# A change to a kernel

A Trainium2 kernel in raw Bass. Each change is traced through the code before it is run; then its result is given, and at the end why.

## The inputs

From the reference program:

~~~python
kernel_name = 'mk_seq_postln_d2_jaxref_r8_128fe3'
~~~

The reference program's inputs, by name, type and shape:

~~~text
L0_attn_x: float32 [16, 256, 128]
L0_attn_Wqkv: float32 [128, 384]
L0_attn_Wproj: float32 [128, 128]
L0_attn_bproj: float32 [128]
L0_attn_q_scale: float32 [8]
L0_attn_k_scale: float32 [8]
L0_ffn_gate_w: float32 [16, 128]
L0_ffn_w1: float32 [16, 128, 512]
L0_ffn_w2: float32 [16, 512, 128]
L1_attn_Wq: float32 [128, 128]
L1_attn_Wk: float32 [128, 128]
L1_attn_Wv: float32 [128, 1024]
L1_attn_Wo: float32 [1024, 128]
L1_ffn_cn_w1: float32 [128, 128]
L1_ffn_cn_b1: float32 [128]
L1_ffn_cn_w2: float32 [128, 64]
L1_ffn_cn_b2: float32 [64]
L1_ffn_cn_w3: float32 [64, 32]
L1_ffn_cn_b3: float32 [32]
L1_ffn_cn_w4: float32 [32, 1]
L1_ffn_cn_b4: float32 [1]
L1_ffn_gc_w1: float32 [128, 64]
L1_ffn_gc_b1: float32 [64]
L1_ffn_gc_w2: float32 [64, 32]
L1_ffn_gc_b2: float32 [32]
L1_ffn_gc_w3: float32 [32, 1]
L1_ffn_gc_b3: float32 [1]
L1_ffn_adaptive_range: float32 [1]
~~~

## The kernel

This version passes the check below. Parts that the changes do not touch are left out, as marked.

~~~python
from contextlib import ExitStack
import concourse.bass as bass
from concourse import mybir
FP32 = mybir.dt.float32
BF16 = mybir.dt.bfloat16
I32 = mybir.dt.int32
U32 = mybir.dt.uint32
ALU = mybir.AluOpType
ACT = mybir.ActivationFunctionType
AX = mybir.AxisListType
P = 128
B, N, C = 16, 256, 128
NB = N // P
T = B * N
H, HD = 16, 8
DV = 64
PAIRS = H // 2
QUADS = H // 4
EPS_LN = 1e-5
EPS_RMS = 1e-8
SCALE = HD ** -0.5
E, FF = 16, 512
CAP = int(1.25 * T / E)
CAP += CAP % 2
SLOTS = E * CAP
FC = FF // P
class Steps:
    def __init__(self, eng, sem, per_batch):
        self.eng, self.sem, self.per_batch = eng, sem, per_batch
    def batch(self, b):
        self.base, self.n = b * self.per_batch, 0
        return self
    def did(self, ins):
        ins.then_inc(self.sem, 1)
        self.n += 1
    def wait(self):
        self.eng.wait_ge(self.sem, self.base + self.n)
    def end(self):
        assert self.n == self.per_batch, (self.n, self.per_batch)
def at_least(eng, sem, value):
    if not isinstance(value, int) or value > 0:
        eng.wait_ge(sem, value)
def wait_apart(eng, k, *waits):
    waits = [(sem, value if isinstance(value, int) else eng.compute_val(value)) for sem, value in waits]
    eng.wait_ge(k["constants_set"], 1)
    for sem, value in waits:
        at_least(eng, sem, value)
def pipelined(eng, step, ahead, behind, total=B, unroll=2, first=0):
    lo, hi = max(behind, first), total - ahead
    hi -= (hi - lo) % unroll
    for b in range(-ahead, lo):
        step(b, b // unroll, b % unroll)
    with eng.Fori(0, (hi - lo) // unroll) as turn:
        for b in range(lo, lo + unroll):
            step(turn * unroll + b, turn + b // unroll, b % unroll)
    for b in range(hi, total + behind):
        step(b, b // unroll, b % unroll)
def real(b):
    return not isinstance(b, int) or 0 <= b < B
def unrolled(step, ahead, behind):
    for b in range(-ahead, B + behind):
        step(b, b // 2, b % 2)
# ... lines 63 to 66 left out
P_RING = 4
X2_RING = 8
def load_slots(eng, part, parts, q_ring, k_ring, loaded, queries=True, keys=True):
    for slot, (of_q, of_k) in enumerate(zip(Q_PARTS, K_PARTS)):
        if queries and of_q == part:
            eng.dma_start(q_ring[slot:P:8, :, :], parts[:, part, 0:N]).then_inc(loaded, 16)
# ... lines 73 to 149 stand in the diff
    VW = 2 * HD
    VQ = 8 * VW + VW
    G2 = NB * H * 2
    VG = C + E
    def v_first(j):
        return VQ * j - VW * (j % 2)
    with ExitStack() as ctx:
        sb = lambda name, shape, dt: ctx.enter_context(nc.sbuf_tensor("l0_" + name, shape, dt))
        pb = lambda name, shape, dt: ctx.enter_context(nc.psum_tensor("l0_" + name, shape, dt))
        sem = lambda name: ctx.enter_context(nc.semaphore("l0_" + name))
        two = range(2)
        w_qkv = sb("w_qkv", [P, 3 * C], FP32)
        w_val = sb("w_val", [P, VG], FP32)
        w_proj = sb("w_proj", [P, VG], FP32)
        b_col = sb("b_col", [P, 1], FP32)
        gate_bias = sb("gate_bias", [P, E], FP32)
        b_proj = sb("b_proj", [P, C], FP32)
        xin = [sb(f"xin{i}", [P, NB, C], FP32) for i in two]
# ... lines 168 to 176 left out
        rest = sb("rest", [P, 2 * N], FP32)
        q_ring, k_ring = k["q_ring"], k["k_ring"]
        vpad = [sb(f"vpad{i}", [P, NB, QUADS * VQ], FP32) for i in two]
        probs = [sb(f"probs{i}", [P, SC], FP32) for i in range(RING)]
# ... lines 181 to 193 left out
        below = k["x3"][:, 0:T // P * E // C, :].rearrange("p a b -> p (a b)").rearrange("p (n e) -> p n e", e=E)
        cand = sb("cand", [P, NB, E], FP32)
        first = sb("first", [P, NB], FP32)
# ... lines 197 to 200 left out
        above = sb("above", [P, T // P], FP32)
        apart = sb("apart", [P, NB], FP32)
        moved = sb("moved", [P, NB], FP32)
        esum = sb("esum", [P, T // P], FP32)
        prob = sb("prob", [P, T // P], FP32)
# ... lines 206 to 209 left out
        ps_b = pb("ps_b", [P, 512], FP32)
        w_qkv_in, w_in, cleared, w_val_set = (sem(n) for n in ("w_qkv_in", "w_in", "cleared", "w_val_set"))
        v_ones, weight_step = sem("v_ones"), sem("weight_step")
        x_in, xr_in = [sem(f"x_in{i}") for i in two], [sem(f"xr_in{i}") for i in two]
        xT_ps, xT_sb, qk_ps, sq_sb, v_ps, v_sb = (sem(n) for n in ("xT_ps", "xT_sb", "qk_ps", "sq_sb", "v_ps", "v_sb"))
        norm_step, qkT_ps, hi_sb = (sem(n) for n in ("norm_step", "qkT_ps", "hi_sb"))
        split_step, lo_sb = sem("split_step"), sem("lo_sb")
        stacks_in = [sem(f"stacks_in{i}") for i in range(RINGS)]
        scores_ps, probs_sb, pv_done, o_out = (sem(n) for n in ("scores_ps", "probs_sb", "pv_done", "o_out"))
# ... lines 219 to 226 stand in the diff
        CONTEXT_AT = 1
        STATS = 1 + 2 * NB
        V_OUT = NB
        W_IN = 16 * (2 + 2 * 4)
        ring_full = lambda b: (b // RINGS + 1) * 16 * SLOT_LOADS
        def rows(dram, b):
# ... lines 233 to 258 stand in the diff
                        sp.wait_ge(cleared, 2 * RINGS)
                    else:
                        sp.wait_ge(scores_ps, (b + 3 - RINGS) * CHUNKS)
                    sp.wait_ge(hi_sb, b + 3)
                    load_slots(sp, 0, parts[p], q_ring[i], k_ring[i], stacks_in[i])
                    sp.wait_ge(split_step, (b + 3) * SPLIT)
                    load_slots(sp, 1, parts[p], q_ring[i], k_ring[i], stacks_in[i])
                    sp.wait_ge(lo_sb, b + 3)
                    load_slots(sp, 2, parts[p], q_ring[i], k_ring[i], stacks_in[i])
# ... lines 268 to 280 stand in the diff
                if c == 0:
                    pe.wait_ge(stacks_in[i], ring_full(b))
                at_least(pe, probs_sb, b * CHUNKS + c - 1)
                for e in two:
# ... lines 285 to 289 left out
            def context(b, p, c):
                j, kb = divmod(c, NB)
                t, u = divmod(j, 2)
# ... lines 293 to 298 left out
                for g in range(4):
                    f = v_first(j) + 32 * g
                    last = pe.matmul(ps_o[32 * g:32 * g + 32, t * N:(t + 1) * N], vpad[p][:, kb, f:f + 32],
                                     probs[c % RING][:, g * N:(g + 1) * N],
                                     start=u == 0 and kb == 0, stop=u == 1 and kb == NB - 1)
                last.then_inc(pv_done, 1)
            def step(b, hb, p):
                o = 1 - p
                for c in range(CHUNKS):
                    if c < CHUNKS - 1 and real(b):
                        scores(b, p, c + 1)
                    if c == 6 and real(b + 2):
                        pe.wait_ge(norm_step, (b + 3) * NORM)
                        for n in range(2 * NB):
                            s, j = divmod(n, NB)
                            last = pe.transpose(ps_a[0][:, n * P:(n + 1) * P], qkn[p][:, j, s * C:(s + 1) * C], ident[:, :])
                        last.then_inc(qkT_ps, 1)
                    if c == 0 and real(b + 2):
                        pe.wait_ge(x_in[p], (hb + 2) * 16)
                        if real(b + 1):
                            pe.wait_ge(split_step, (b + 1) * SPLIT + 1)
                        for j in range(NB):
                            last = pe.transpose(ps_a[0][:, j * P:(j + 1) * P], xin[p][:, j, :], ident[:, :])
                        last.then_inc(xT_ps, 1)
                    if c == 0 and real(b - 1):
                        context(b - 1, o, CHUNKS - 1)
                    if c == 0 and real(b + 2):
# ... lines 326 to 337 stand in the diff
                            pe.matmul(ps_b[:, E:2 * E], attT[:, P:2 * P], k["gate_T"][:, :], start=True, stop=True)\
                              .then_inc(fold_ps, 1)
                    if c == CONTEXT_AT and real(b - 1):
                        pe.wait_ge(o_out, b)
                        if b == 1:
                            pe.wait_ge(fold_sb, 4)
                        at_least(pe, rank_step, (b - 2) * RANK + 2)
                        for q in range(NB):
                            for t in range(2):
                                last = pe.transpose(ps_b[:, (2 * q + t) * P:(2 * q + t + 1) * P],
                                                    o_sb[:, t * N + q * P:t * N + (q + 1) * P], ident[:, :])
# ... lines 349 to 351 left out
                    if c == CONTEXT_AT + 1 and real(b - 1):
                        pe.wait_ge(att_step, b * ATT)
                        for j in range(NB):
                            last = pe.transpose(ps_b[:, j * P:(j + 1) * P], att[:, j * C:(j + 1) * C], ident[:, :])
                        last.then_inc(attT_ps, 1)
                    if c == CONTEXT_AT + 2 and real(b - 1):
                        pe.wait_ge(attT_sb, b)
                        for j in range(NB):
                            last = pe.matmul(ps_b[:, j * VG:(j + 1) * VG], attT[:, j * P:(j + 1) * P], w_proj[:, :],
# ... lines 361 to 371 left out
                    if c == CHUNKS - 1 and real(b - 1):
                        pe.wait_ge(gate_step, b * GATE)
                        at = lambda n: ps_b[:, NB * VG + n * E:NB * VG + (n + 1) * E]
                        pe.matmul(at(0), k["tri_bf"][:, :], hot_bf[:, 0, :], start=True, stop=True)
                        pe.matmul(at(1), k["ones_bf"][:, :], hot_bf[:, 0, :], start=True, stop=False)
                        pe.matmul(at(1), k["tri_bf"][:, :], hot_bf[:, 1, :], start=False, stop=True)
                        pe.matmul(at(2), k["ones_bf"][:, :], hot_bf[:, 0, :], start=True, stop=False)
                        pe.matmul(at(2), k["ones_bf"][:, :], hot_bf[:, 1, :], start=False, stop=True)\
                          .then_inc(rank_ps, 1)
# ... lines 381 to 396 stand in the diff
                o = 1 - p
                for c in range(CHUNKS):
                    if c == 0 and real(b + 2):
                        act.wait_ge(xT_ps, b + 3)
# ... lines 401 to 406 left out
                    if c == 1 and real(b + 2):
# ... lines 408 to 412 left out
                        if b == -2:
                            act.wait_ge(w_in, W_IN)
                            act.activation(attT[:, P:2 * P], k["zeros"][:, 0:P], ACT.Identity, bias=b_col[:, :]).then_inc(fold_sb, 1)
                            act.wait_ge(fold_ps, 1)
                            act.activation(attT[:, 0:P], ps_b[:, 0:P], ACT.Copy).then_inc(fold_sb, 1)
                            act.wait_ge(fold_ps, 2)
                            act.activation(w_proj[:, C:VG], ps_b[:, 0:E], ACT.Copy).then_inc(fold_sb, 1)
                            act.activation(gate_bias[:, :], ps_b[:, E:2 * E], ACT.Copy).then_inc(fold_sb, 1)
                    if c == CONTEXT_AT + 1 and real(b - 1):
                        act.wait_ge(attT_ps, b)
                        at_least(act, proj_ps, b - 1)
                        act.activation(attT[:, :], ps_b[:, 0:N], ACT.Copy).then_inc(attT_sb, 1)
# ... lines 425 to 433 left out
                    if c == CHUNKS - 1 and real(b + 1):
# ... lines 435 to 438 left out
                        for j in range(NB):
                            dst = vpad[o][:, j, :].rearrange("p (q g w) -> p q g w", q=QUADS, w=VW)
                            act.activation(dst[:, :, 0:8:2, 0:HD],
                                           ps_a[1][:, j * VG:j * VG + C].rearrange("p (q g w) -> p q g w", q=QUADS, w=HD),
# ... lines 443 to 445 left out
                                       ps_a[1][:, 0:NB * VG].rearrange("p (j c) -> p j c", c=VG)[:, :, C:VG],
                                       ACT.Copy).then_inc(of_x_in, 1)
            unrolled(step, 2, 1)
            act.wait_ge(weight_step, 1)
# ... lines 450 to 457 stand in the diff
            dve.tensor_copy(w_val[:, C:VG], k["gate_T"][:, :]).then_inc(w_val_set, 1)
            before, dump = k["slots_before"], k["dump"]
            norm, split, attn = Steps(dve, norm_step, NORM), Steps(dve, split_step, SPLIT), Steps(dve, att_step, ATT)
            ln, gate, route = Steps(dve, ln_step, LN), Steps(dve, gate_step, GATE), Steps(dve, rank_step, RANK)
            over = lambda a, n: a.unsqueeze(2).broadcast_to([P, a.shape[1], n])
            each = lambda a: a.unsqueeze(1).broadcast_to([P, NB, a.shape[1]])
            def roots(b):
                s = norm
                s.wait()
                s.did(dve.tensor_scalar(nr_y[:, :].bitcast(I32), ms[:, :].bitcast(I32), -0.5, GUESS, ALU.mult, ALU.add))
# ... lines 468 to 472 left out
                s.did(dve.scalar_tensor_tensor(nr_y[:, :], nr_t[:, :], -3.0, nr_y[:, :], ALU.add, ALU.mult))
# ... lines 474 to 479 left out
                s.did(dve.scalar_tensor_tensor(nr_t[:, :], nr_t[:, :], -40.0 / 3.0, nr_t[:, :], ALU.add, ALU.mult))
                s.wait()
                s.did(dve.scalar_tensor_tensor(rms[:, :], nr_t[:, :], 80.0, rms[:, :], ALU.add, ALU.mult))
            def over_rms(b):
                s = norm
                s.wait()
                s.did(dve.tensor_scalar(rms[:, :], rms[:, :], -3.0 / 256.0 * HD ** -0.5, EPS_RMS, ALU.mult, ALU.add))
# ... lines 487 to 501 left out
                    s.did(dve.tensor_tensor(kn, kn, k["qks"][:, :].unsqueeze(1).unsqueeze(3).broadcast_to([P, 2, HD, H // 2]),
                                            ALU.mult))
# ... lines 504 to 517 left out
                s.did(dve.scalar_tensor_tensor(cand[:, :, :], here, 0.0, each(k["backwards"][:, :]), ALU.is_ge, ALU.mult))
# ... lines 519 to 560 left out
            def step(b, hb, p):
# ... lines 562 to 588 left out
                if real(b + 2):
# ... lines 590 to 594 left out
                    s.did(dve.tensor_copy(parts[p][:, 1, :], rest[:, :]))
# ... lines 596 to 617 left out
                    s.end()
                if real(b - 1) and not real(b):
                    ranks(b - 1)
                    routes(b - 1, (b - 1) // 2, o)
            unrolled(step, 2, 1)
# ... lines 623 to 628 stand in the diff
                pool.memset(vpad[i][:, :, :], 0.0).then_inc(v_ones, 1)
            pool.wait_ge(v_ones, 2)
            for i in two:
                ones = vpad[i][:, :, :].rearrange("p j (q g w) -> p (j q) g w", q=QUADS, w=VW)[:, :, 0:8:2, HD]
                pool.memset(ones, 1.0).then_inc(v_ones, 1)
            def step(b, hb, p):
                o = 1 - p
                if real(b):
                    if b == 0:
                        pool.wait_ge(w_in, W_IN)
                    pool.wait_ge(xr_in[p], (hb + 1) * 16)
# ... lines 640 to 645 stand in the diff
                    pool.tensor_tensor(rstd[:, (b - 1) * NB:b * NB], veps[:, :], k["minus_half"][:, 0:NB], ALU.pow).then_inc(pow_step, 1)
                if real(b + 2):
                    pool.wait_ge(split_step, (b + 3) * SPLIT)
                    pool.tensor_tensor(parts[p][:, 2, :], rest[:, :], parts[p][:, 1, :], ALU.subtract).then_inc(lo_sb, 1)
                if real(b + 1):
                    if b == -1:
                        pool.wait_ge(fold_sb, 4)
                    pool.wait_ge(of_x_in, b + 2)
                    pool.tensor_tensor(of_x[(b + 1) % 4][:, :, :], of_x[(b + 1) % 4][:, :, :],
                                       gate_bias[:, :].unsqueeze(1).broadcast_to([P, NB, E]), ALU.add).then_inc(of_x_set, 1)
                if real(b - 1):
                    if b == 1:
                        pool.wait_ge(disp_zero, 16 * (SLOTS // (5 * P)))
                    pool.wait_ge(ln_step, b * LN)
                    pool.wait_ge(rank_step, b * RANK)
                    for j in range(NB):
                        pool.indirect_dma_start(out=disp_d, out_offset=bass.IndirectOffsetOnAxis(ap=sidx[o][:, j:j + 1], axis=0),
                                                in_=x1[o][:, j, :], in_offset=None).then_inc(sent[o], 16)
            unrolled(step, 2, 1)
            for i in two:
                pool.wait_ge(sent[i], 16 * NB * B // 2)
# ... lines 667 to 680 left out
def load_second_layer(pool, k, a, cleared, loaded):
    load = lambda dst, src: pool.dma_start(dst, src).then_inc(loaded, 16)
    column, repeated = (lambda v: v.unsqueeze(1)), (lambda v: v[None, :].broadcast_to([P, 1]))
    (w1, w2, w3, w4), (b1, b2, b3, b4) = k["cn_w"], k["cn_b"]
# ... lines 685 to 694 left out
    for u, half in enumerate(a["L1_attn_Wo"].rearrange("(u i d) c -> u d i c", u=2, d=DV)):
# ... lines 696 to 713 left out
    pool.wait_ge(loaded, 16 * (8 + 2 * 2 + 2 * 4 + 8))
    pool.wait_ge(cleared, 3 + QUADS)
def experts(nc, k, a, disp_d, eout_d):
    TILES = [(t, min(P, CAP - t)) for t in range(0, CAP, P)]
    FULL = CAP // P
    with ExitStack() as ctx:
        sb = lambda name, shape, dt: ctx.enter_context(nc.sbuf_tensor("ex_" + name, shape, dt))
        pb = lambda name, shape, dt: ctx.enter_context(nc.psum_tensor("ex_" + name, shape, dt))
        sem = lambda name: ctx.enter_context(nc.semaphore("ex_" + name))
        two = range(2)
# ... lines 724 to 733 left out
        block = ctx.enter_context(nc.Block())
        w1_sb, w2_sb, w_in = k["w1"], k["w2"], k["w_in"]
        W = len(w1_sb)
        w1, w2 = a["L0_ffn_w1"], a["L0_ffn_w2"]
# ... lines 738 to 748 left out
        def _(sp):
            def step(e, he, q):
                p = q % 2
                if real(e + 3):
                    wait_apart(sp, k, (xeT_ps, e + 2))
                    for dram, sbuf in tiles(disp_d, e + 3, xe[1 - p]):
                        sp.dma_start(sbuf, dram).then_inc(xe_in[1 - p], 16)
                if real(e):
                    wait_apart(sp, k, (y_sb, (e + 1) * len(ye_parts)))
                    for dram, sbuf in tiles(eout_d, e, ye[p]):
                        sp.dma_start(dram, sbuf).then_inc(ye_out[p], 16)
                if real(e) and real(e + W):
                    wait_apart(sp, k, (y_ps, e + 1))
                    sp.dma_start(w1_sb[q][:, :], expert(w1, e + W)).then_inc(w_in[q], 16)
                    sp.dma_start(w2_sb[q][:, :, :], expert(w2, e + W).rearrange("(f p) c -> p f c", p=P)).then_inc(w_in[q], 16)
            pipelined(sp, step, 3, 0, E, W)
            for i in two:
                sp.wait_ge(ye_out[i], LOADS * E // 2)
        @block.tensor
        def _(pe):
            def step(e, he, q):
                p, o = q % 2, 1 - q % 2
                half = lambda d: (he * W + q + d) // 2 if isinstance(he, int) else he * (W // 2) + (q + d) // 2
                if real(e + 1):
                    qn = (q + 1) % W
                    pe.wait_ge(w_in[qn], ((he + (q + 1) // W) + 1) * 32)
                    pe.wait_ge(xeT_sb, e + 2)
                    for f in range(FC):
                        if f % 2 == 0:
                            at_least(pe, h_sb, (e + 1) * 2 - 1 + f // 2)
                        last = pe.matmul(ps_h[f // 2][:, f % 2, 0:CAP], w1_sb[qn][:, f * P:(f + 1) * P], xeT[o][:, :],
                                         start=True, stop=True)
                        if f % 2:
                            last.then_inc(h_ps, 1)
                if real(e + 2):
                    pe.wait_ge(xe_in[p], (half(2) + 1) * LOADS)
                    at_least(pe, xeT_sb, e + 2)
                    for t, n in TILES:
                        last = pe.transpose(ps_x[:, t:t + n], xe[p][0:n, t // P, :], k["ident"][0:n, 0:n])
                    last.then_inc(xeT_ps, 1)
                if real(e):
                    pe.wait_ge(h_sb, (e + 1) * 2)
                    at_least(pe, y_sb, (e - 1) * len(ye_parts))
                    for t, n in TILES:
                        for f in range(FC):
                            last = pe.matmul(ps_y[p][0:n, t // P * C:(t // P + 1) * C], hT[p][:, f, t:t + n],
                                             w2_sb[q][:, f, :], start=f == 0, stop=f == FC - 1)
                    last.then_inc(y_ps, 1)
            pipelined(pe, step, 2, 0, E, W, first=2)
        @block.scalar
        def _(act):
            def step(e, he, q):
                o = 1 - q % 2
                if real(e + 1):
                    for i in two:
                        act.wait_ge(h_ps, (e + 1) * 2 + i + 1)
                        at_least(act, y_ps, e)
                        act.activation(hT[o][:, 2 * i:2 * i + 2, :], ps_h[i][:, :, 0:CAP], ACT.Gelu_apprx_tanh).then_inc(h_sb, 1)
            pipelined(act, step, 2, 0, E, W, first=1)
        @block.gpsimd
        def _(pool):
            load_second_layer(pool, k, a, cleared, later_in)
            for ring in k["k_ring"]:
                for row in (63, 127):
                    pool.dma_start(ring[row:row + 1, :, :], k["ones_bf"][0:H // 2 * N // P, :]).then_inc(rows_set, 16)
            pool.wait_ge(rows_set, 2 * RINGS * 16)
        @block.vector
        def _(dve):
            def step(e, he, q):
                p = q % 2
                half = lambda d: (he * W + q + d) // 2 if isinstance(he, int) else he * (W // 2) + (q + d) // 2
                if real(e + 2):
                    dve.wait_ge(xeT_ps, e + 3)
                    at_least(dve, h_ps, (e + 1) * 2)
                    dve.tensor_copy(xeT[p][:, :], ps_x[:, 0:CAP]).then_inc(xeT_sb, 1)
                if real(e):
                    dve.wait_ge(y_ps, e + 1)
                    at_least(dve, ye_out[p], LOADS * half(0))
                    for r, c in ye_parts:
                        dve.tensor_copy(ye[p][r, c, :], ps_y[p][r, c.start * C:c.stop * C].rearrange("p (t c) -> p t c", c=C))\
                           .then_inc(y_sb, 1)
            pipelined(dve, step, 2, 0, E, W, first=2)
def second_layer(nc, k, rden_d, x1_d, eout_d, out):
    PRE = 8
    CYCLES, HALVES, GROUPS, GB = 3, 2, 4, 4
# ... lines 834 to 837 left out
    BATCHES = HB // NB
    F2, F3 = C // 2, C // 4
    Q = C // 4
    with ExitStack() as ctx:
        sb = lambda name, shape, dt: ctx.enter_context(nc.sbuf_tensor("l1_" + name, shape, dt))
        pb = lambda name, shape, dt: ctx.enter_context(nc.psum_tensor("l1_" + name, shape, dt))
        sem = lambda name: ctx.enter_context(nc.semaphore("l1_" + name))
        two = range(2)
# ... lines 846 to 858 left out
        rest = sb("rest", [P, 2 * N], FP32)
# ... lines 860 to 864 left out
        all_probs = sb("probs", [P, P_RING, 2, 2 * N], FP32)
        probs = [all_probs[:, i, :, :] for i in range(P_RING)]
# ... lines 867 to 870 left out
        table_in = sb("table_in", [P, 1], FP32)
# ... lines 872 to 880 left out
        xT_ps, xT_sb, qk_ps, hi_sb, split_step, lo_sb = (sem(n) for n in ("xT_ps", "xT_sb", "qk_ps", "hi_sb", "split_step", "lo_sb"))
# ... lines 882 to 892 left out
        (w1, w2, w3, w4), (b1, b2, b3, b4) = k["cn_w"], k["cn_b"]
# ... lines 894 to 906 left out
        base = sb("base", [P, HALVES, BATCHES], FP32)
        crossed = sb("crossed", [P, 2, ALL], FP32)
        straight = sb("straight", [P, 2, ALL], FP32)
        both, squares = sb("both", [P, 2, HB], FP32), sb("squares", [P, 2, HB], FP32)
# ... lines 911 to 930 left out
        at = {pair: i for i, pair in enumerate(order)}
# ... lines 932 to 934 left out
        block = ctx.enter_context(nc.Block())
# ... lines 936 to 938 left out
        def rows(dram, b):
            return dram[b * N:(b + 1) * N, :].rearrange("(j p) c -> p j c", p=P)
# ... lines 941 to 943 left out
        def _(sp):
# ... lines 945 to 950 left out
            def load_x1(b):
                at_least(sp, x2_step, (b - 2) * X2 + NB)
                sp.dma_start(xa[b % 2][:, :, :], rows(x1_d, b)).then_inc(xa_in[b % 2], 16)
# ... lines 954 to 968 left out
            def step(b):
                if real(b - 1):
# ... lines 971 to 975 left out
                    for u in two:
                        sp.dma_start(rrep[u * DV:(u + 1) * DV, :, :, :],
                                     src[u, :, 0:QUADS, :].unsqueeze(0).broadcast_to([DV, 2, QUADS, N])).then_inc(rrep_in, 16)
# ... lines 979 to 1001 left out
        def _(pe):
            ident, ident_bf = k["ident"], k["ident_bf"]
            pe.wait_ge(w_turned, 1)
            def x_by_channel(b):
                if real(b):
# ... lines 1007 to 1012 left out
                    last.then_inc(xT_ps, 1)
# ... lines 1014 to 1143 left out
            def step(b):
# ... lines 1145 to 1194 left out
            def layer1(n, g):
# ... lines 1196 to 1201 left out
                pe.matmul(ps_1[at[n, g] % 2], w1[:, :], x3T[g][:, :], start=True, stop=True).then_inc(h1_ps, 1)
# ... lines 1203 to 1329 left out
        def _(act):
            def exponential(b, c):
                if real(b):
                    act.wait_ge(key_ps, b * PRE + c + 1)
                    at_least(act, sum_ps, b * QUADS + c // 2 - P_RING // 2 + 1)
                    act.activation(probs[c % P_RING][:, :, 0:N + P], by_key[:, :, 0:N + P], ACT.Exp, scale=SCALE).then_inc(p_sb, 1)
            def x_out(b):
                if real(b):
                    act.wait_ge(xT_ps, b + 1)
# ... lines 1339 to 1390 left out
            def step(b):
# ... lines 1392 to 1537 left out
        def _(dve):
            dve.tensor_copy(w_qk[:, :].rearrange("p (s r c h) -> p (s r) c h", s=2, r=2, h=8),
                            w_qk_in[:, :].rearrange("p (s r h c) -> p (s r) c h", s=2, r=2, c=HD)).then_inc(w_turned, 1)
# ... lines 1541 to 1580 left out
            def maxima(b, c):
                if real(b):
# ... lines 1583 to 1586 left out
                    dve.tensor_reduce(neg_max[:, :, half, :, h].rearrange("p a u -> p u a"),
                                      query_scores(b, c)[:, :, 0:3 * P].rearrange("p u (a q) -> p u a q", a=3),
                                      AX.X, ALU.max, negate=True).then_inc(max_done, 1)
# ... lines 1590 to 1625 left out
            def step(b):
# ... lines 1627 to 1647 left out
            def set_up():
                dve.tensor_copy(g3_rep[:, :], g3[:, :].broadcast_to([F3, P])).then_inc(setup, 1)
# ... lines 1650 to 1659 left out
            def token_sums(s, g):
                dve.wait_ge(x3T_sb, at[s, g] + 1)
                dve.tensor_reduce(context_sum[:, s, 2 * g:2 * g + 2], x3T[g][:, :].rearrange("p (b n) -> p b n", n=N),
                                  AX.X, ALU.add).then_inc(summed, 1)
            def global_part(s):
                dve.wait_ge(g_sb, (s + 1) * G)
                dve.tensor_scalar(base[:, s, :], tanh_g[:, :], spread_g[:, :], 0.1, ALU.mult, ALU.add).then_inc(base_set, 1)
# ... lines 1667 to 1678 left out
            def couple(n):
# ... lines 1680 to 1683 left out
                dve.scalar_tensor_tensor(coupling[:, cycle, of_half(s)].rearrange("p (b j) -> p b j", j=NB),
                                         tanh_t[:, :].rearrange("p (b j) -> p b j", j=NB), spread_t[:, :],
                                         base[:, s, :].unsqueeze(2).broadcast_to([P, BATCHES, NB]),
                                         ALU.mult, ALU.add).then_inc(couple_step, 1)
# ... lines 1688 to 1728 left out
            def last_factors(s, part, roots, steps):
                blocks, n = slice(s * HB + part.start, s * HB + part.stop), part.stop - part.start
                dve.wait_ge(root_set, roots)
                dve.tensor_tensor(factors[:, :, blocks], both[:, :, part],
                                  rstd[:, part].unsqueeze(1).broadcast_to([P, 2, n]), ALU.mult).then_inc(factor_step, 1)
                dve.wait_ge(factor_step, steps + 1)
# ... lines 1735 to 1819 left out
        def _(pool):
            def root(pow_sem, step_sem, done, mv, veps, rstd, b):
                if real(b):
                    pool.wait_ge(step_sem, done)
                    pool.tensor_scalar(veps[:, :], mv[:, :, 1], EPS_LN, None, ALU.add).then_inc(pow_sem, 1)
                    pool.wait_ge(pow_sem, b * POW + 1)
                    pool.tensor_tensor(rstd, veps[:, :], k["minus_half"][:, 0:NB], ALU.pow).then_inc(pow_sem, 1)
            def mask(b, c):
                if real(b):
                    pool.wait_ge(p_sb, b * PRE + c + 1)
                    corners = probs[c % P_RING][:, :, :].rearrange("p u (a q) -> p (u a) q", q=N)[:, :, 0:P]
                    pool.affine_select(out=corners, in_=corners, compare_op=ALU.is_ge, fill=0.0, base=0,
                                       pattern=[[0, 4], [1, P]], channel_multiplier=-1).then_inc(masked, 1)
# ... lines 1833 to 1840 left out
            def low_part(b):
                if real(b):
                    pool.wait_ge(split_step, (b + 1) * SPLIT)
                    pool.tensor_tensor(parts[b % 2][:, 2, :], rest[:, :], parts[b % 2][:, 1, :], ALU.subtract).then_inc(lo_sb, 1)
# ... lines 1845 to 1858 left out
            def step(b):
# ... lines 1860 to 1887 left out
            def last_root(s, part):
                pool.wait_ge(var_step, (s + 1) * VAR)
                pool.tensor_tensor(rstd[:, part], var[:, part],
                                   k["minus_half"][:, 0:1].broadcast_to([P, part.stop - part.start]), ALU.pow).then_inc(root_set, 1)
# ... lines 1892 to 1917 left out
def program(nc, a, out, debug=None):
    x = a["L0_attn_x"].rearrange("b n c -> (b n) c")
    scratch = lambda name, shape, dt: nc.dram_tensor(name, shape, dt, kind="Internal").ap()
    x1_d = scratch("x1_d", [T, C], FP32) if not debug else debug["x1"]
    disp_d = scratch("disp_d", [SLOTS + T, C], FP32)
    eout_d = scratch("eout_d", [SLOTS, C], FP32) if not debug else debug["eout"]
    rden_d = scratch("rden_d", [2, P, N], FP32)
    with ExitStack() as ctx:
        sb = lambda name, shape, dt: ctx.enter_context(nc.sbuf_tensor(name, shape, dt))
        k = {
            "ident": sb("ident", [P, P], FP32), "ident_bf": sb("ident_bf", [P, P], BF16),
            "tri_bf": sb("tri_bf", [P, P], BF16), "ones_bf": sb("ones_bf", [P, P], BF16),
            "ones": sb("ones", [P, P], FP32), "corner": sb("corner", [P, 2 * P], BF16),
            "zeros": sb("zeros", [P, 5 * C], FP32), "minus_half": sb("minus_half", [P, 4], FP32),
            "backwards": sb("backwards", [P, E], FP32), "gate_T": sb("gate_T", [P, E], FP32),
            "slots_before": sb("slots_before", [P, E], FP32),
            "dump": sb("dump", [P, T // P], FP32), "qks": sb("qks", [P, HD], FP32),
            "minus_bound": sb("minus_bound", [P, 1], FP32),
            "w_both": sb("w_both", [P, 4, 2, FF], FP32),
            "w_in": [ctx.enter_context(nc.semaphore(f"expert_in{i}")) for i in range(4)],
            "constants_set": ctx.enter_context(nc.semaphore("constants_set")),
            "fetch": sb("fetch", [P, T // P], U32), "weight": sb("weight", [P, T // P], FP32),
            "q_ring": [sb(f"q_ring{i}", [P, H // 2, N], BF16) for i in range(RINGS)],
            "k_ring": [sb(f"k_ring{i}", [P, H // 2, N], BF16) for i in range(RINGS)],
            **second_layer_weights(sb),
            "x3": sb("x3", [P, T // P, C], FP32),
            "mv3": sb("mv3", [P, T // P, 2], FP32), "rstd3": sb("rstd3", [P, T // P], FP32),
# ... lines 1945 to 1952 stand in the diff
_INS = ['L0_attn_x', 'L0_attn_Wqkv', 'L0_attn_Wproj', 'L0_attn_bproj',
        'L0_attn_q_scale', 'L0_attn_k_scale', 'L0_ffn_gate_w', 'L0_ffn_w1',
        'L0_ffn_w2', 'L1_attn_Wq', 'L1_attn_Wk', 'L1_attn_Wv',
        'L1_attn_Wo', 'L1_ffn_cn_w1', 'L1_ffn_cn_b1', 'L1_ffn_cn_w2',
# ... lines 1957 to 1973 left out
~~~

## The check

Each version is built for the chip and then run in the instruction-level simulator with its race detector on. The run must end, and the outputs must be finite and agree with the reference within bounds. A version can fail by a data race, a semaphore race, a deadlock, NaN or inf, wrong values, a read of memory that it has not written, or a refusal by the build. The simulator fills memory that was never written with NaN and refuses most reads of bytes that still belong to an earlier tile.

## Change 1, to the kernel above

~~~diff
--- before.py
+++ after.py
@@ -73,77 +73,81 @@
         if keys and of_k == part:
             eng.dma_start(k_ring[slot:P:8, :, :], parts[:, part, N:2 * N]).then_inc(loaded, 16)
 GUESS = float(0x5F3759DF)
-def constants(nc, k, gate_w, q_scale, k_scale):
-    with ExitStack() as ctx:
+class Constants:
+    def __init__(self, nc, ctx, k):
         sb = lambda name, shape, dt: ctx.enter_context(nc.sbuf_tensor(name, shape, dt))
         sem = lambda name: ctx.enter_context(nc.semaphore(name))
-        iota_base = sb("iota_base", [P, E], I32)
-        iota_back = sb("iota_back", [P, E], I32)
-        iota_dump = sb("iota_dump", [P, T // P], I32)
-        gate_rows = sb("gate_rows", [E, C], FP32)
-        ks = sb("ks_rep", [P, HD], FP32)
-        small = sb("bound_parts", [P, 4], FP32)
-        gps = ctx.enter_context(nc.psum_tensor("gate_ps", [P, 2 * E], FP32))
-        filled, cut, loaded = sem("filled"), sem("cut"), sem("loaded")
-        gate_turned, step = sem("gate_turned"), sem("const_step")
-        block = ctx.enter_context(nc.Block())
-        @block.sync
-        def _(sp):
-            sp.dma_start(gate_rows[:, :], gate_w).then_inc(loaded, 16)
-            sp.dma_start(k["qks"][:, :], q_scale[None, :].broadcast_to([P, HD])).then_inc(loaded, 16)
-            sp.dma_start(ks[:, :], k_scale[None, :].broadcast_to([P, HD])).then_inc(loaded, 16)
-        @block.gpsimd
-        def _(pool):
-            pool.memset(k["ident"][:, :], 0.0).then_inc(filled, 1)
-            pool.memset(k["tri_bf"][:, :], 1.0).then_inc(filled, 1)
-            pool.memset(k["corner"][:, :], 0.0).then_inc(filled, 1)
-            pool.iota(iota_base[:, :], pattern=[[CAP, E]], base=0, channel_multiplier=0).then_inc(filled, 1)
-            pool.iota(iota_back[:, :], pattern=[[-1, E]], base=E, channel_multiplier=0).then_inc(filled, 1)
-            pool.iota(iota_dump[:, :], pattern=[[P, T // P]], base=SLOTS, channel_multiplier=1).then_inc(filled, 1)
-            pool.wait_ge(filled, 6)
-            pool.affine_select(out=k["ident"][:, :], in_=k["ident"][:, :], compare_op=ALU.not_equal, fill=1.0,
-                               base=0, pattern=[[-1, P]], channel_multiplier=1).then_inc(cut, 1)
-            pool.affine_select(out=k["tri_bf"][:, :], in_=k["tri_bf"][:, :], compare_op=ALU.is_ge, fill=0.0,
-                               base=0, pattern=[[1, P]], channel_multiplier=-1).then_inc(cut, 1)
-            pool.wait_ge(cut, 2)
-            for half in range(2):
-                rows = k["corner"][64 * half:64 * half + 64, :].rearrange("p (a b) -> p a b", b=P)
-                pool.affine_select(out=rows, in_=rows, compare_op=ALU.is_ge, fill=-1e30,
-                                   base=0, pattern=[[0, 2], [-1, P]], channel_multiplier=1).then_inc(cut, 1)
-        @block.tensor
-        def _(pe):
-            pe.wait_ge(loaded, 48)
-            pe.wait_ge(cut, 1)
-            pe.transpose(gps[:, 0:E], gate_rows[:, :], k["ident"][0:E, 0:E]).then_inc(gate_turned, 1)
-            pe.wait_ge(step, 5)
-            pe.matmul(gps[:, E:2 * E], k["ones"][:, :], k["gate_T"][:, :], start=True, stop=True).then_inc(gate_turned, 1)
-        @block.vector
-        def _(dve):
-            s = Steps(dve, step, 99).batch(0)
-            s.did(dve.memset(k["ones"][:, :], 1.0))
-            s.did(dve.memset(k["ones_bf"][:, :].bitcast(I32), 0x3F803F80))
-            s.did(dve.memset(k["minus_half"][:, :], -0.5))
-            s.did(dve.memset(k["zeros"][:, :], 0.0))
-            dve.wait_ge(gate_turned, 1)
-            s.did(dve.tensor_copy(k["gate_T"][:, :], gps[:, 0:E]))
-            dve.wait_ge(gate_turned, 2)
-            s.did(dve.scalar_tensor_tensor(k["gate_T"][:, :], gps[:, E:2 * E], -1.0 / C, k["gate_T"][:, :], ALU.mult, ALU.add))
-            dve.wait_ge(cut, 4)
-            s.did(dve.tensor_copy(k["ident_bf"][:, :], k["ident"][:, :]))
-            s.did(dve.tensor_copy(k["backwards"][:, :], iota_back[:, :]))
-            s.did(dve.tensor_copy(k["slots_before"][:, :], iota_base[:, :]))
-            s.did(dve.tensor_copy(k["dump"][:, :], iota_dump[:, :]))
-            s.wait()
-            s.did(dve.tensor_scalar(k["slots_before"][:, :], k["slots_before"][:, :], -1.0, None, ALU.add))
-            dve.wait_ge(loaded, 48)
-            s.did(dve.tensor_tensor(k["qks"][:, :], k["qks"][:, :], ks[:, :], ALU.mult))
-            s.wait()
-            s.did(dve.tensor_reduce(small[:, 0:1], k["qks"][:, :], AX.X, ALU.max, apply_absolute_value=True))
-            s.wait()
-            s.did(dve.tensor_scalar(k["minus_bound"][:, :], small[:, 0:1], -HD * SCALE, None, ALU.mult))
-            s.wait()
-            dve.nop().then_inc(k["constants_set"], 1)
-def l0_layer(nc, k, x, Wqkv, Wproj, bproj, w1, w2, x1_d, disp_d):
+        self.k = k
+        self.iota_base = sb("iota_base", [P, E], I32)
+        self.iota_back = sb("iota_back", [P, E], I32)
+        self.iota_dump = sb("iota_dump", [P, T // P], I32)
+        self.gate_rows = sb("gate_rows", [E, C], FP32)
+        self.ks = sb("ks_rep", [P, HD], FP32)
+        self.small = sb("bound_parts", [P, 4], FP32)
+        self.filled, self.cut, self.loaded = sem("filled"), sem("cut"), sem("loaded")
+        self.gate_turned, self.made = sem("gate_turned"), sem("const_step")
+    def loads(self, sp, gate_w, q_scale, k_scale):
+        k = self.k
+        sp.dma_start(self.gate_rows[:, :], gate_w).then_inc(self.loaded, 16)
+        sp.dma_start(k["qks"][:, :], q_scale[None, :].broadcast_to([P, HD])).then_inc(self.loaded, 16)
+        sp.dma_start(self.ks[:, :], k_scale[None, :].broadcast_to([P, HD])).then_inc(self.loaded, 16)
+    def shapes(self, pool):
+        k = self.k
+        pool.memset(k["ident"][:, :], 0.0).then_inc(self.filled, 1)
+        pool.wait_ge(self.filled, 1)
+        pool.affine_select(out=k["ident"][:, :], in_=k["ident"][:, :], compare_op=ALU.not_equal, fill=1.0,
+                           base=0, pattern=[[-1, P]], channel_multiplier=1).then_inc(self.cut, 1)
+        pool.memset(k["tri_bf"][:, :], 1.0).then_inc(self.filled, 1)
+        pool.memset(k["corner"][:, :], 0.0).then_inc(self.filled, 1)
+        pool.iota(self.iota_base[:, :], pattern=[[CAP, E]], base=0, channel_multiplier=0).then_inc(self.filled, 1)
+        pool.iota(self.iota_back[:, :], pattern=[[-1, E]], base=E, channel_multiplier=0).then_inc(self.filled, 1)
+        pool.iota(self.iota_dump[:, :], pattern=[[P, T // P]], base=SLOTS, channel_multiplier=1).then_inc(self.filled, 1)
+        pool.wait_ge(self.filled, 6)
+        pool.affine_select(out=k["tri_bf"][:, :], in_=k["tri_bf"][:, :], compare_op=ALU.is_ge, fill=0.0,
+                           base=0, pattern=[[1, P]], channel_multiplier=-1).then_inc(self.cut, 1)
+        pool.wait_ge(self.cut, 2)
+        for half in range(2):
+            rows = k["corner"][64 * half:64 * half + 64, :].rearrange("p (a b) -> p a b", b=P)
+            pool.affine_select(out=rows, in_=rows, compare_op=ALU.is_ge, fill=-1e30,
+                               base=0, pattern=[[0, 2], [-1, P]], channel_multiplier=1).then_inc(self.cut, 1)
+    def turn_gate(self, pe, ps):
+        k = self.k
+        pe.wait_ge(self.loaded, 48)
+        pe.wait_ge(self.cut, 1)
+        pe.transpose(ps[:, 0:E], self.gate_rows[:, :], k["ident"][0:E, 0:E]).then_inc(self.gate_turned, 1)
+    def sum_gate(self, pe, ps):
+        k = self.k
+        pe.wait_ge(self.made, 5)
+        pe.matmul(ps[:, E:2 * E], k["ones"][:, :], k["gate_T"][:, :], start=True, stop=True).then_inc(self.gate_turned, 1)
+    def fills(self, dve):
+        k = self.k
+        s = self.steps = Steps(dve, self.made, 99).batch(0)
+        s.did(dve.memset(k["zeros"][:, :], 0.0))
+        s.did(dve.memset(k["ones"][:, :], 1.0))
+        s.did(dve.memset(k["ones_bf"][:, :].bitcast(I32), 0x3F803F80))
+        s.did(dve.memset(k["minus_half"][:, :], -0.5))
+    def rest(self, dve, ps):
+        k, s = self.k, self.steps
+        dve.wait_ge(self.gate_turned, 1)
+        s.did(dve.tensor_copy(k["gate_T"][:, :], ps[:, 0:E]))
+        dve.wait_ge(self.cut, 4)
+        s.did(dve.tensor_copy(k["ident_bf"][:, :], k["ident"][:, :]))
+        s.did(dve.tensor_copy(k["backwards"][:, :], self.iota_back[:, :]))
+        s.did(dve.tensor_copy(k["slots_before"][:, :], self.iota_base[:, :]))
+        s.did(dve.tensor_copy(k["dump"][:, :], self.iota_dump[:, :]))
+        s.wait()
+        s.did(dve.tensor_scalar(k["slots_before"][:, :], k["slots_before"][:, :], -1.0, None, ALU.add))
+        dve.wait_ge(self.loaded, 48)
+        s.did(dve.tensor_tensor(k["qks"][:, :], k["qks"][:, :], self.ks[:, :], ALU.mult))
+        s.wait()
+        s.did(dve.tensor_reduce(self.small[:, 0:1], k["qks"][:, :], AX.X, ALU.max, apply_absolute_value=True))
+        s.wait()
+        s.did(dve.tensor_scalar(k["minus_bound"][:, :], self.small[:, 0:1], -HD * SCALE, None, ALU.mult))
+        dve.wait_ge(self.gate_turned, 2)
+        s.did(dve.scalar_tensor_tensor(k["gate_T"][:, :], ps[:, E:2 * E], -1.0 / C, k["gate_T"][:, :], ALU.mult, ALU.add))
+        s.wait()
+        dve.nop().then_inc(k["constants_set"], 1)
+def l0_layer(nc, k, x, Wqkv, Wproj, bproj, gate_w, q_scale, k_scale, w1, w2, x1_d, disp_d):
     SC = 4 * N
     CHUNKS = QUADS * NB
     RING = 4
@@ -219,8 +223,9 @@
         oT_ps, att_step, attT_ps, attT_sb, proj_ps = (sem(n) for n in ("oT_ps", "att_step", "attT_ps", "attT_sb", "proj_ps"))
         xr_step, ln_step, pow_step, of_x_in, of_x_set = (sem(n) for n in ("xr_step", "ln_step", "pow_step", "of_x_in", "of_x_set"))
         gate_step, exp_sb, rank_ps, rank_step = (sem(n) for n in ("gate_step", "exp_sb", "rank_ps", "rank_step"))
-        fold_ps, fold_sb = sem("fold_ps"), sem("fold_sb")
+        fold_ps, fold_sb, table_in = sem("fold_ps"), sem("fold_sb"), sem("table_in")
         disp_zero = sem("disp_zero")
+        const = Constants(nc, ctx, k)
         x1_out, sent = [sem(f"x1_out{i}") for i in two], [sem(f"sent{i}") for i in two]
         block = ctx.enter_context(nc.Block())
         NORM, SPLIT, ATT, LN, POW, GATE, RANK = 11 + 2 * NB, 2, 2, 1 + 2 * NB + NB, 2, 6, 9
@@ -233,26 +238,35 @@
             return dram[b * N:(b + 1) * N, :].rearrange("(j p) c -> p j c", p=P)
         @block.sync
         def _(sp):
+            def zero_slots(first, last):
+                for n in range(first, last):
+                    part = disp_d[n * 5 * P:(n + 1) * 5 * P, :].rearrange("(p a) c -> p (a c)", a=5)
+                    sp.dma_start(part, k["zeros"][:, :]).then_inc(disp_zero, 16)
+            ZEROS = SLOTS // (5 * P)
+            def expert_weights(n):
+                e, second = divmod(n, 2)
+                if second:
+                    sp.dma_start(k["w2"][e], w2[e].rearrange("(f p) c -> p f c", p=P)).then_inc(k["w_in"][e], 16)
+                else:
+                    sp.dma_start(k["w1"][e], w1[e]).then_inc(k["w_in"][e], 16)
+            sp.dma_start(xin[0][:, :, :], rows(x, 0)).then_inc(x_in[0], 16)
             sp.dma_start(w_qkv[:, :], Wqkv).then_inc(w_qkv_in, 16)
-            def early_loads(b):
-                if b == 0:
-                    for n in range(SLOTS // (5 * P)):
-                        part = disp_d[n * 5 * P:(n + 1) * 5 * P, :].rearrange("(p a) c -> p (a c)", a=5)
-                        sp.dma_start(part, k["zeros"][:, :]).then_inc(disp_zero, 16)
-                if b == 1:
-                    for e, (w1_e, w2_e) in enumerate(zip(k["w1"], k["w2"])):
-                        sp.dma_start(w1_e[:, :], w1[e]).then_inc(k["w_in"][e], 16)
-                        sp.dma_start(w2_e[:, :, :], w2[e].rearrange("(f p) c -> p f c", p=P)).then_inc(k["w_in"][e], 16)
+            const.loads(sp, gate_w, q_scale, k_scale)
+            sp.dma_start(xin[1][:, :, :], rows(x, 1)).then_inc(x_in[1], 16)
+            sp.wait_ge(const.made, 1)
+            zero_slots(0, ZEROS)
             def step(b, hb, p):
                 o = 1 - p
                 if real(b + 3):
-                    at_least(sp, xT_ps, b + 2)
-                    sp.dma_start(xin[o][:, :, :], rows(x, b + 3)).then_inc(x_in[o], 16)
+                    if b + 3 >= 2:
+                        sp.wait_ge(xT_ps, b + 2)
+                        sp.dma_start(xin[o][:, :, :], rows(x, b + 3)).then_inc(x_in[o], 16)
                 if real(b):
                     if real(b - 2):
                         sp.wait_ge(ln_step, (b - 2) * LN + 1)
                     sp.dma_start(xr[p][:, :, :], rows(x, b)).then_inc(xr_in[p], 16)
-                early_loads(b)
+                if 2 <= b < 2 + 2 * len(k["w1"]):
+                    expert_weights(b - 2)
                 if real(b + 2):
                     i = (b + 2) % RINGS
                     if b + 2 < RINGS:
@@ -268,13 +282,13 @@
                 if real(b - 1):
                     sp.wait_ge(ln_step, b * LN)
                     sp.dma_start(rows(x1_d, b - 1), x1[o][:, :, :]).then_inc(x1_out[o], 16)
-            unrolled(step, 3, 1)
+            unrolled(step, 2, 1)
             for i in two:
                 sp.wait_ge(x1_out[i], 16 * B // 2)
         @block.tensor
         def _(pe):
             ident, ident_bf = k["ident"], k["ident_bf"]
-            pe.wait_ge(w_qkv_in, 16)
+            const.turn_gate(pe, ps_b)
             def scores(b, p, c):
                 j, kb = divmod(c, NB)
                 i = b % RINGS
@@ -326,12 +340,16 @@
                         pe.wait_ge(xT_sb, b + 3)
                         at_least(pe, v_sb, (b + 1) * V_OUT)
                         at_least(pe, of_x_in, b + 1)
+                        if b == -2:
+                            pe.wait_ge(w_qkv_in, 16)
                         for j in range(NB):
                             last = pe.matmul(ps_a[j][:, 0:2 * C], xT[p][:, j * P:(j + 1) * P], w_qkv[:, 0:2 * C],
                                              start=True, stop=True)
                         last.then_inc(qk_ps, 1)
                         if b == -2:
+                            const.sum_gate(pe, ps_b)
                             pe.wait_ge(w_in, W_IN)
+                            pe.wait_ge(k["constants_set"], 1)
                             pe.transpose(ps_b[:, 0:P], w_proj[:, 0:C], ident[:, :]).then_inc(fold_ps, 1)
                             pe.wait_ge(fold_sb, 2)
                             pe.matmul(ps_b[:, 0:E], attT[:, 0:P], k["gate_T"][:, :], start=True, stop=True)
@@ -381,16 +399,14 @@
             unrolled(step, 2, 1)
         @block.scalar
         def _(act):
-            act.dma_start(b_proj[:, :], bproj[None, :].broadcast_to([P, C])).then_inc(w_in, 16)
-            act.dma_start(b_col[:, :], bproj.unsqueeze(1)).then_inc(w_in, 16)
-            rows_of = Wproj.rearrange("(r t u e c) n -> t r e u c n", r=2, t=2, u=2, c=HD)
-            for t in two:
-                for g in range(4):
-                    first_row = 64 * t + 16 * g
-                    act.dma_start(w_proj[first_row:first_row + 16, 0:C], rows_of[t, g // 2, g % 2]).then_inc(w_in, 16)
+            act.wait_ge(const.made, 1)
+            act.activation(probs[0][:, 0:1], k["zeros"][:, 0:1], ACT.Exp).then_inc(table_in, 1)
             def exponentials(b, c):
                 act.wait_ge(scores_ps, b * CHUNKS + c + 1)
                 at_least(act, pv_done, b * CHUNKS + c + 1 - RING)
+                if b == 0 and c == 0:
+                    act.wait_ge(table_in, 1)
+                    act.wait_ge(k["constants_set"], 1)
                 act.activation(probs[c % RING][:, :], ps_s[c % 2][:, :], ACT.Exp, bias=k["minus_bound"][:, :],
                                scale=SCALE).then_inc(probs_sb, 1)
             def step(b, hb, p):
@@ -450,8 +466,11 @@
             act.activation(below, below, ACT.Exp).then_inc(exp_sb, 1)
         @block.vector
         def _(dve):
+            const.fills(dve)
             for i in range(RINGS):
                 dve.memset(q_ring[i][:, :, :].bitcast(FP32), 0.0).then_inc(cleared, 1)
+            const.rest(dve, ps_b)
+            dve.wait_ge(k["constants_set"], 1)
             dve.wait_ge(w_qkv_in, 16)
             dve.tensor_copy(w_val[:, 0:C].rearrange("p (q r w) -> p q r w", q=QUADS, r=2),
                             w_qkv[:, 2 * C:3 * C].rearrange("p (r q w) -> p q r w", q=QUADS, r=2)).then_inc(w_val_set, 1)
@@ -623,6 +642,15 @@
             weights()
         @block.gpsimd
         def _(pool):
+            const.shapes(pool)
+            pool.dma_start(b_proj[:, :], bproj[None, :].broadcast_to([P, C])).then_inc(w_in, 16)
+            pool.dma_start(b_col[:, :], bproj.unsqueeze(1)).then_inc(w_in, 16)
+            rows_of = Wproj.rearrange("(r t u e c) n -> t r e u c n", r=2, t=2, u=2, c=HD)
+            for t in two:
+                for g in range(4):
+                    first_row = 64 * t + 16 * g
+                    pool.dma_start(w_proj[first_row:first_row + 16, 0:C], rows_of[t, g // 2, g % 2]).then_inc(w_in, 16)
+            pool.wait_ge(const.cut, 4)
             for i in range(RINGS):
                 pool.memset(k_ring[i][:, :, :].bitcast(FP32), 0.0).then_inc(cleared, 1)
             for i in two:
@@ -640,6 +668,8 @@
                     pool.tensor_tensor(xr[p][:, :, :], xr[p][:, :, :],
                                        b_proj[:, :].unsqueeze(1).broadcast_to([P, NB, C]), ALU.add).then_inc(xr_step, 1)
                 if real(b - 1):
+                    if b == 1:
+                        pool.wait_ge(k["constants_set"], 1)
                     at_least(pool, ln_step, (b - 1) * LN + STATS)
                     pool.tensor_scalar(veps[:, :], mv[:, :, 1], EPS_LN, None, ALU.add).then_inc(pow_step, 1)
                     pool.wait_ge(pow_step, (b - 1) * POW + 1)
@@ -1945,8 +1975,8 @@
         }
         k["w1"] = [k["w_both"][:, i, 0, :] for i in range(4)]
         k["w2"] = [k["w_both"][:, i, 1, :].rearrange("p (f c) -> p f c", c=C) for i in range(4)]
-        constants(nc, k, a["L0_ffn_gate_w"], a["L0_attn_q_scale"], a["L0_attn_k_scale"])
         l0_layer(nc, k, x, a["L0_attn_Wqkv"], a["L0_attn_Wproj"], a["L0_attn_bproj"],
+                 a["L0_ffn_gate_w"], a["L0_attn_q_scale"], a["L0_attn_k_scale"],
                  a["L0_ffn_w1"], a["L0_ffn_w2"], x1_d, disp_d)
         experts(nc, k, a, disp_d, eout_d)
         second_layer(nc, k, rden_d, x1_d, eout_d, out)
~~~

### Trace

1. The hunks, in order.
 - `constants()` becomes class `Constants`: methods `loads`, `shapes`, `turn_gate`, `sum_gate`, `fills`, `rest`. The private block and the PSUM tensor `gate_ps` go; `zeros` becomes the first DVE fill; the second `gate_T` operation moves to the end.
 - Semaphore `table_in` and `const` are added inside `l0_layer`.
 - SP: `xin[0]` and `xin[1]` are loaded before the loop; constants load; zeroing waits `made`; expert weights spread over b = 2..9; `unrolled(step, 2, 1)`.
 - PE: `turn_gate` on `ps_b` replaces the `w_qkv_in` wait, which moves to b = -2; `sum_gate` and a `constants_set` wait are added.
 - ACT: its weight DMAs go; an Exp into `probs[0][:, 0:1]` is added; `exponentials` gains two waits.
 - DVE: `fills`, then `q_ring` clears, then `rest`, then a `constants_set` wait.
 - Pool: `shapes`, the ten weight DMAs, a `cut` wait, and a `constants_set` wait at b == 1.
 - `program`: the `constants` call goes and arguments are passed on.

2. The removed block ended with every constant complete, so each reader needs its own order now. On Pool, the `ident` memset gives `filled` 1, the select waits 1 and gives `cut` 1. Five more fills (`tri_bf`, `corner`, three iotas) make 6, matching `wait_ge(self.filled, 6)`. The `tri_bf` select gives `cut` 2, and the two `corner` halves give 4. The first `cut` comes from `ident`, and Pool's queue is strict FIFO; the per-core caveat about Pool-to-Pool reads is met by the `filled` and `cut` waits. Thus `pe.wait_ge(self.cut, 1)` covers `ident`.

3. `made` on DVE: zeros 1, ones 2, ones_bf 3, minus_half 4, `gate_T` copy 5. SP waits 1 before reading `zeros` for the eight zeroing DMAs (SLOTS = 16 * 320 = 5120, over 640). ACT waits 1 before its Exp reads `zeros`, which covers the later fold read too. `sum_gate` waits 5, covering `ones` and `gate_T`. Only DVE increments it, so no other increment can satisfy those waits.

4. Does `rest` race within DVE? `slots_before` is rewritten after `s.wait()`; `qks` is multiplied after `loaded` 48, the full total of three DMAs; the reduce and `minus_bound` each follow `s.wait()`. `cut` 4 implies `filled` 6, so the iotas have landed. The final `gate_T` update waits `gate_turned` 2, which is the matmul that waited `made` 5, so the copy is complete and PE has finished reading. `s.wait()` then precedes the `nop`. The Trainium skill's warning about a trailing nop concerns increments without a prior wait; here the wait is on engine-attached increments, so `constants_set` is a sound signal.

5. PSUM `ps_b` has three users. PE transposes into columns 0:E (`gate_turned` 1); DVE copies them (made 5); PE then writes E:2E after made 5; DVE reads after `gate_turned` 2. PE's next write, the `w_proj` transpose, stands behind `pe.wait_ge(k["constants_set"], 1)`. So DVE and PE never meet in that bank, and ACT reads it only after `fold_ps`. Between `turn_gate` and `sum_gate` PE writes only `ps_a`. No collision remains.

6. Can it lock? DVE in `rest` waits for `gate_turned` 2. PE reaches `sum_gate` at b = -2 after `x_in[0]` 16, `xT_sb` 1, `w_qkv_in` 16 and the qk matmuls. Its other waits in that step are `at_least` values (b + 1) * V_OUT = -2 and -1, skipped. `xT_sb` comes from ACT, which has waited only `made` 1, given before `rest`, and `xT_ps` 1; lines 401 to 406 are left out. Pool's `cut` 4 and SP's `loaded` depend on no other engine. SP's wait on `made` 1 needs only the first memset. PE's `w_in` wait then needs Pool's DMAs, issued before Pool waits on any other engine. The chain ends; no cycle appears in the printed lines.

7. SP's x loads. The prologue gives `x_in[0]` 16 and `x_in[1]` 16. At b = -2, b + 3 = 1, skipped. At b = -1, p = 1, o = 0: waits `xT_ps` 1, loads row 2 into `xin[0]`, giving 32. At b = 0: waits 2, loads row 3 into `xin[1]`. At b = 12: row 15 into `xin[1]`; from 13 none. PE waits (hb + 2) * 16: b = -2 has hb = -1, so 16; b = 0 gives 32. Dropping step -3 loses only the first load, which the prologue does.

8. Expert weights: b = 2 gives n = 0 (e 0, w1), b = 9 gives n = 7 (e 3, w2). Each `w_in[e]` gets 32, as `experts` waits for `((he ...) + 1) * 32`. Entries of `k["w1"]` and `k["w2"]` are already access patterns, the latter in "p f c" form, so the bare index has matching shapes.

9. Weight DMAs on Pool: 2 + 2 * 4 = 10, 160 = `W_IN`. Nothing casts, so any queue may take them. Readers: ACT's fold and PE wait `w_in`, and Pool's `b_proj` add waits it at b == 0. `w_qkv` is first read by the qk matmul, behind the moved wait; DVE has its own.

10. Remaining constants. `minus_bound`: the `b == 0 and c == 0` wait precedes the first use. `probs[0]`: the early Exp wrote it, and `table_in` 1 orders the second write. `minus_half`: Pool waits at b == 1, its first pow. `ident_bf`, `tri_bf`, `ones_bf` on PE follow the b = -2 wait. DVE's `gate_T`, `backwards`, `dump`, `qks` follow its own. `corner` is not used in the printed first-layer lines.

11. `cleared` still totals 2 * RINGS: DVE clears `q_ring` before `rest`, and Pool clears `k_ring`, so SP's wait is met. Space grows by 64 + 64 + 128 + 512 + 64 + 16 = 848 bytes a partition, while a PSUM tensor goes; the total cannot be formed.

12. Weighing: no fault was met. The riskiest new access is the sharing of `ps_b` between gate folding on DVE and the `w_proj` transpose on PE, closed by `pe.wait_ge(k["constants_set"], 1)`; the next is `zeros`, closed by the `made` 1 waits. The forecast is that the version passes, with the left-out ACT lines as the residual doubt.

Verdict before the run: it passes the check (chance of passing: 86 in 100).

### Result

The version passed the check. It also gave the right result on a Trainium2 chip.

## Why change 1 passed

A near version failed with a data race:

~~~text
RaceCondition: Serialization hazard (Pool instruction with Q7 core 0 writing SBUF partitions 64-79 then Pool instruction with Q7 core 4 writing SBUF partitions 64-79): the earlier instruction is Pool instruction #15 and engine Pool is only synchronized with Pool instructions through #13 when the current instruction issues; two Q7 cores both reading, or both writing, the same 16 SBUF partitions at the same time can corrupt data and hang the Pool engine (seen on trn2 hardware). Make the Pool engine wait for the earlier instruction's completion before it issues the current one.
Earlier instruction:
[cut]
~~~

From that version to this one:

~~~diff
--- before.py
+++ after.py
@@ -651,4 +651,5 @@
                     first_row = 64 * t + 16 * g
                     pool.dma_start(w_proj[first_row:first_row + 16, 0:C], rows_of[t, g // 2, g % 2]).then_inc(w_in, 16)
+            pool.wait_ge(const.cut, 4)
             for i in range(RINGS):
                 pool.memset(k_ring[i][:, :, :].bitcast(FP32), 0.0).then_inc(cleared, 1)
~~~

The place that could most easily break is the start of the Pool stream. `shapes` ends with two `affine_select` calls on `k["corner"]`; the second (half = 1) starts at partition 64. Settled rule: in a Pool compute instruction the Q7 cores are counted from the operand's start partition, so core 0 writes partitions 64-79 there. The next compute instructions are the `k_ring` memsets from partition 0, where core 4 owns 64-79. The GPSIMD page of the Trainium skill says consecutive Pool instructions are not a barrier between cores; the message adds that two cores writing the same 16 partitions can corrupt data and hang the engine.

`pool.wait_ge(const.cut, 4)` keeps it right. `cut` reaches 4 only after the `ident`, `tri_bf` and two `corner` selects. The near version lacked only that line, and the message names core 0, then core 4, on partitions 64-79, with Pool synchronized only through #13 against #15. That pair is likely the second `corner` select and the first `k_ring` memset; the message's instruction listing is cut. The DMAs between them carry no wait on `cut`. Inside `shapes`, `pool.wait_ge(self.cut, 2)` orders the `tri_bf` select before the selects that follow. Before the change, `corner` was cut in a separate block, so its end stood between.

The trace in hindsight. The forecast was right, but the deciding wait was only listed: step 1 notes "a `cut` wait", and step 2 treats just reads across cores ("Pool-to-Pool reads is met by the `filled` and `cut` waits"). No step asks what happens when an operand starting at partition 64 is followed by one starting at 0. Step 12 names `ps_b` as the riskiest access instead.

Step 11 is false: "64 + 64 + 128 + 512 + 64 + 16 = 848 bytes"; `ks_rep` is [P, HD] with HD = 8, so 32 bytes, and the sum is 816. Steps 6 and 12 left the ACT lines as doubt; the pass settles that no deadlock occurs in the simulator, and the chip run gave the right result.

To carry over. When Pool work from a separate block is merged ahead of other Pool work, compare the start partitions of neighbouring compute instructions; where they differ and the partitions overlap, check for a wait on the earlier one's completion.
